# A change to a kernel

A Trainium2 kernel in Tile for eight cores. Each change is traced through the code before it is run; then its result is given, and at the end why.

## The inputs

From the reference program:

~~~python
kernel_name = 'mk_xattn_ffn_d1_seqx_r4_b8bc81'
~~~

The reference program's inputs, by name, type and shape, before any split over the cores:

~~~text
x: bfloat16 [8, 112, 1024]
ctx_4096: bfloat16 [8, 375, 1024]
L0_xattn_Wq: bfloat16 [1024, 4096]
L0_xattn_Wk: bfloat16 [1024, 512]
L0_xattn_Wv: bfloat16 [1024, 512]
L0_xattn_Wo: bfloat16 [4096, 1024]
L0_ffn_gate_w: bfloat16 [1024, 8]
L0_ffn_up_w: bfloat16 [1024, 2048]
L0_ffn_down_w: bfloat16 [2048, 1024]
L0_ffn_fc1_w: bfloat16 [1024, 512]
L0_ffn_fc2_w: bfloat16 [512, 1024]
L0_ffn_expert_w: bfloat16 [512, 512]
L0_ffn_ln_gamma: bfloat16 [1024]
L0_ffn_ln_beta: bfloat16 [1024]
~~~

## The kernel

This version passes the check below.

~~~python
import contextlib
import ml_dtypes
import numpy as np
import concourse.bass as bass
import concourse.tile as tile
from concourse import mybir
from concourse.libnrt import (
    PhysicalAddress,
    TRN2_NUM_CORES_PER_NODE,
    get_dma_mask_from_physical,
    logical_to_physical_core_id,
)
from concourse.kernels.custom_comms.operand import DstId, remote_transfer
BF = mybir.dt.bfloat16
F32 = mybir.dt.float32
ACTF = mybir.ActivationFunctionType
ALU = mybir.AluOpType
AX = mybir.AxisListType
D = 1024
NT = 112
NC_ = 375
KV = NT + NC_
KVP = 512
H2 = NT // 2
EPS = 1e-5
XPAD = 384
LAP = XPAD - NC_
CN = (128, 128, 128, KV - XPAD)
NDT = 20
def input_shard_spec():
    pair = ("core_a", "core_b")
    return {
        "x": (pair, None, None),
        "ctx_4096": (pair, None, None),
        "L0_xattn_Wq": (None, "hbm"),
        "L0_xattn_Wk": (None, "hbm"),
        "L0_xattn_Wv": (None, "hbm"),
        "L0_xattn_Wo": ("hbm", None),
    }
def _arm_info(arm):
    rank = arm.logical % 8
    first = arm.logical - rank
    phys = [
        logical_to_physical_core_id(
            (first + r) % TRN2_NUM_CORES_PER_NODE, arm.node_id_4, trn_type="TRN2"
        )
        for r in range(8)
    ]
    return rank, phys
def _engines(ps, pd, n=16):
    mask = get_dma_mask_from_physical(ps, pd)
    mine = [e for e in range(16) if mask >> e & 1][:n]
    return sum(1 << e for e in mine), len(mine)
def kernel(tc, ins, outs):
    nc = tc.nc
    x_in, ctx_in = ins["x"], ins["ctx_4096"]
    wq_in, wk_in, wv_in, wo_in = (ins["L0_xattn_" + n] for n in ("Wq", "Wk", "Wv", "Wo"))
    f = {n: ins["L0_ffn_" + n] for n in ("gate_w", "up_w", "down_w", "fc1_w", "fc2_w", "expert_w", "ln_gamma", "ln_beta")}
    out = outs[0]
    ET = mybir.EngineType
    ident_d = nc.inline_tensor(np.eye(128).astype(ml_dtypes.bfloat16), name="ident_table")
    nc.scalar.preload_act_table_set("natural_log_exp_and_others")
    with (
        tc.sbuf_pool(name="w", bufs=1) as wp,
        tc.sbuf_pool(name="work", bufs=2) as sp,
        tc.psum_pool(name="psc", bufs=2) as p_sc,
        tc.psum_pool(name="ppt", bufs=2) as p_pt,
        tc.psum_pool(name="pav", bufs=1) as p_av,
        tc.psum_pool(name="pmm", bufs=3) as p_mm,
        tc.tile_pool(name="dram", bufs=1, space=bass.MemoryType.DRAM) as dp,
    ):
        def pers(name, shape, dt=BF, tag=None):
            return wp.tile(shape, dt, name=name, tag=tag or name)
        ident = pers("ident", [128, 128])
        ones = pers("ones", [128, 128])
        onesm = pers("onesm", [128, 128])
        xin = pers("xin", [NT, 2, D])
        wkv = pers("wkv", [128, 2, 8, 256], tag="WKV")
        wk, wv = wkv[:, 0], wkv[:, 1]
        wq = [pers("wq0", [128, 8, 1024], tag="W1"), pers("wq1", [128, 8, 1024], tag="W2")]
        wo = [pers("wo0", [128, 16, 512]), pers("wo1", [128, 16, 512])]
        up = [pers("up0", [128, 8, 1024]), pers("up1", [128, 8, 1024])]
        hTb = [pers("hT0", [128, 8, XPAD], tag="HT0"), pers("hT1", [128, 8, XPAD + 16])]
        ctxs = [[(0, 128), (128, 128), (256, NC_ - 256)],
                [(0, 128 - LAP), (128 - LAP, 128), (256 - LAP, 128)]]
        hT = [[h[:, :, o + a:o + a + n] for a, n in cx] for h, o, cx in zip(hTb, (0, LAP), ctxs)]
        xT = pers("xT", [128, 8, 2, NT])
        q0 = pers("q0", [128, 2, 8, NT])
        q1 = pers("q1", [128, 2, 2, 8, H2])
        kT = [pers("kT_0", [128, 2, KV]), pers("kT_1", [128, 2, KV])]
        v = [pers("v_0", [128, 4, 256]), pers("v_1", [128, 4, 256])]
        a0 = pers("a0", [128, 16, NT])
        a1 = pers("a1", [128, 2, 2, 8, H2])
        part = [pers(f"part{t}", [128, 8, H2]) for t in range(2)]
        recv = [pers(f"recv{t}", [128, 8, H2]) for t in range(2)]
        own0 = pers("own0", [128, 8, H2], F32)
        probs = [pers(f"probs{i}", [128, KVP]) for i in range(6)]
        gamma = pers("gamma", [H2, D])
        beta = pers("beta", [H2, D])
        epst = pers("epst", [128, 1], F32)
        gate = pers("gate", [128, 8, 8])
        exw = pers("exw", [128, 4, 512])
        HALVES, WHOLE = [slice(0, 512), slice(512, D)], [slice(0, D)]
        groups = [(0, 0, H2, WHOLE), (1, 0, H2, HALVES)]
        gath = [[dp.tile([8, g[2], p.stop - p.start], BF, name=f"gath{i}{j}") for j, p in enumerate(g[3])]
                for i, g in enumerate(groups)]
        dma = nc.sync.dma_start
        wkr = wk_in.rearrange("(k p) n -> p k n", p=128)
        adma = nc.scalar.dma_start
        rows = ctx_in.rearrange("b s d -> (b s) d")
        def ctx_load(b, c):
            r0 = c * 128 + b * (2 * NC_ - XPAD)
            nc.sync.dma_start_transpose(out=hTb[b][:, :, c * 128:(c + 1) * 128], in_=rows[r0:r0 + 128, :])
        ctx_load(0, 0)
        adma(out=wk, in_=wkr)
        pid = nc.sync.partition_id()
        own = (pid & 1) * H2
        oth = H2 - own
        dma(out=xin[0:H2], in_=x_in[:, bass.ds(oth, H2), :].rearrange("b s d -> s b d"))
        dma(out=xin[H2:NT], in_=x_in[:, bass.ds(own, H2), :].rearrange("b s d -> s b d"))
        ctx_load(0, 1)
        ctx_load(0, 2)
        ctx_load(1, 0)
        dma(out=ident[:], in_=ident_d[:])
        dma(out=wv, in_=wv_in.rearrange("(k p) n -> p k n", p=128))
        ctx_load(1, 1)
        ctx_load(1, 2)
        pid_a = nc.scalar.partition_id()
        wqv = wq_in.rearrange("(k p) n -> p k n", p=128)
        for i in range(4):
            dma(out=wq[0][:, :, i * 256:(i + 1) * 256], in_=wqv[:, :, i * 256:(i + 1) * 256])
        nc.vector.memset(probs[0][:], 0.0)
        nc.gpsimd.memset(epst[:], EPS)
        nc.gpsimd.memset(ones[:], 1.0)
        nc.gpsimd.memset(onesm[:], 1.0 / D)
        for t in probs[1:]:
            nc.gpsimd.memset(t[:, KV:KVP], 0.0)
        mm = nc.tensor.matmul
        def rstd_of(mv, n):
            rstd = sp.tile([n, 1], F32, name="rstd", tag="rstd")
            nc.scalar.activation(rstd[:], mv[:, 1:2], ACTF.Ln, bias=epst[0:n], scale=1.0)
            nc.scalar.activation(rstd[:], rstd[:], ACTF.Exp, scale=-0.5)
            return rstd
        def aggr(st, n):
            mv = sp.tile([n, 2], F32, name="mv", tag="mv")
            nc.vector.bn_aggr(mv[:], st[:].rearrange("p a b -> p (a b)"))
            return mv
        xn, ln1 = [], {}
        def ln1_stats(b):
            st = sp.tile([NT, 2, 6], F32, name="st", tag="bnst")
            for i in range(2):
                nc.vector.bn_stats(st[:, i, :], xin[:, b, i * 512:(i + 1) * 512])
            ln1[b] = aggr(st, NT)
        def ln1_stats_act(b):
            junk = sp.tile([NT, D], BF, name="junk", tag="xn", bufs=3)
            sums = sp.tile([NT, 2], F32, name="sums", tag="sums")
            nc.scalar.activation(junk[:], xin[:, b, :], ACTF.Copy, accum_out=sums[:, 0:1])
            nc.scalar.activation(junk[:], xin[:, b, :], ACTF.Square, accum_out=sums[:, 1:2])
            mv = sp.tile([NT, 2], F32, name="mv", tag="mv")
            sq = sp.tile([NT, 1], F32, name="msq", tag="msq")
            nc.vector.tensor_scalar(mv[:], sums[:], 1.0 / D, None, op0=ALU.mult)
            nc.vector.tensor_tensor(sq[:], mv[:, 0:1], mv[:, 0:1], op=ALU.mult)
            nc.vector.tensor_tensor(mv[:, 1:2], mv[:, 1:2], sq[:], op=ALU.subtract)
            nc.vector.tensor_scalar(mv[:, 1:2], mv[:, 1:2], 0.0, None, op0=ALU.max)
            ln1[b] = mv
        def ln1_norm(b):
            mv = ln1[b]
            rstd = rstd_of(mv, NT)
            t = sp.tile([NT, D], BF, name=f"xn{b}", tag="xn", bufs=3)
            nc.vector.tensor_scalar(t[:], xin[:, b, :], mv[:, 0:1], rstd[:], op0=ALU.subtract, op1=ALU.mult)
            xn.append(t)
        evac_turn = [0]
        early = [True]
        def evac(dst, src):
            evac_turn[0] ^= 1
            if evac_turn[0] or early[0]:
                nc.scalar.copy(dst, src)
            else:
                nc.vector.tensor_copy(dst, src)
        def x_transpose(b):
            def go():
                ps = p_mm.tile([128, 8, 128], BF, name="tps", tag="mm")
                for k in range(8):
                    nc.tensor.transpose(ps[:, k, 0:NT], xn[b][:, k * 128:(k + 1) * 128], ident[0:NT, 0:NT])
                if b == 0:
                    nc.vector.tensor_copy(xT[:, :, b, :], ps[:, :, 0:NT])
                    nc.vector.tensor_copy(hTb[0][:, :, NC_:XPAD], ps[:, :, 0:LAP])
                else:
                    nc.scalar.copy(xT[:, :, b, :], ps[:, :, 0:NT])
                    nc.scalar.copy(hTb[1][:, :, XPAD:XPAD + LAP], ps[:, :, 0:LAP])
            return go
        def k_ctx(b, c):
            def go():
                ps = p_mm.tile([128, 2, 128], F32, name="kps", tag="mm")
                a, n = ctxs[b][c]
                for h in range(2):
                    for k in range(8):
                        mm(ps[:, h, 0:n], wk[:, k, h * 128:(h + 1) * 128], hT[b][c][:, k, :], start=(k == 0), stop=(k == 7))
                evac(kT[b][:, :, a:a + n], ps[:, :, 0:n])
            return go
        def k_x(h):
            def go():
                ps = p_mm.tile([128, 2, NT], F32, name="kxps", tag="mm")
                for k in range(8):
                    mm(ps[:].rearrange("p b n -> p (b n)"), wk[:, k, h * 128:(h + 1) * 128],
                       xT[:, k].rearrange("p b n -> p (b n)"), start=(k == 0), stop=(k == 7))
                nc.vector.tensor_copy(kT[0][:, h, NC_:KV], ps[:, 0, :])
                nc.scalar.copy(kT[1][:, h, NC_:KV], ps[:, 1, :])
            return go
        def v_proj(b, c):
            def go():
                ps = p_mm.tile([128, 512], F32, name="vps", tag="mm")
                n = CN[c]
                for k in range(8):
                    if c == 3:
                        lhs = xT[:, k, b, NT - n:NT]
                    else:
                        lhs = hTb[b][:, k, b * LAP + c * 128:b * LAP + (c + 1) * 128]
                    mm(ps[0:n, 0:256], lhs, wv[:, k, :], start=(k == 0), stop=(k == 7))
                evac(v[b][0:n, c, :], ps[0:n, 0:256])
            return go
        SC = float(1.0 / np.sqrt(128.0))
        def q_proj(kv, g):
            def go():
                ps = p_mm.tile([128, 2, 2, NT], F32, name="qps", tag="mm")
                for i in range(2):
                    for k in range(8):
                        mm(ps[:, i].rearrange("p b n -> p (b n)"), wq[kv][:, k, (g + i) * 128:(g + i + 1) * 128],
                           xT[:, k].rearrange("p b n -> p (b n)"), start=(k == 0), stop=(k == 7))
                nc.vector.tensor_scalar(q0[:, kv, g:g + 2, :], ps[:, :, 0, :], SC, None, op0=ALU.mult)
                nc.scalar.mul(
                    q1[:, kv, :, g:g + 2, :].rearrange("p t g n -> p g t n"),
                    ps[:, :, 1, :].rearrange("p g (t n) -> p g t n", t=2), SC)
            return go
        def q_early(g):
            def go():
                ps = p_mm.tile([128, 2, 168], F32, name="qps", tag="mm")
                for i in range(2):
                    for k in range(8):
                        mm(ps[:, i], wq[1][:, k, (g + i) * 128:(g + i + 1) * 128],
                           xT[:, k].rearrange("p b n -> p (b n)")[:, 0:168], start=(k == 0), stop=(k == 7))
                nc.vector.tensor_scalar(q0[:, 1, g:g + 2, :], ps[:, :, 0:NT], SC, None, op0=ALU.mult)
                nc.scalar.mul(q1[:, 1, 0, g:g + 2, :], ps[:, :, NT:168], SC)
            return go
        def q_late(g):
            def go():
                ps = p_mm.tile([128, 4, H2], F32, name="qps", tag="mm")
                for i in range(4):
                    for k in range(8):
                        mm(ps[:, i], wq[1][:, k, (g + i) * 128:(g + i + 1) * 128], xT[:, k, 1, H2:NT],
                           start=(k == 0), stop=(k == 7))
                nc.scalar.mul(q1[:, 1, 1, g:g + 4, :], ps[:], SC)
            return go
        chunks = []
        for kv in range(2):
            qf = q0[:, kv].rearrange("p g n -> p (g n)")
            af = a0[:, kv * 8:(kv + 1) * 8, :].rearrange("p g n -> p (g n)")
            for j in range(7):
                chunks.append((0, kv, 128, qf[:, j * 128:(j + 1) * 128], af[:, j * 128:(j + 1) * 128]))
        for js in (range(4), range(4, 7)):
            for kv in range(2):
                qf = q1[:, kv].rearrange("p t g n -> p (t g n)")
                af = a1[:, kv].rearrange("p t g n -> p (t g n)")
                for j in js:
                    chunks.append((1, kv, 128, qf[:, j * 128:(j + 1) * 128], af[:, j * 128:(j + 1) * 128]))
        NCH = len(chunks)
        state, sums_of = {}, {}
        ris = pers("ris", [128, NCH], F32)
        def stage_s(i):
            b, kv, m, q, _ = chunks[i]
            ps = p_sc.tile([128, 512], F32, name="sps", tag="sc")
            mm(ps[0:m, 0:KV], q, kT[b][:, kv, :], start=True, stop=True)
            nm = sp.tile([128, 1], F32, name="nm", tag="nm", bufs=4)
            nc.vector.tensor_reduce(nm[0:m], ps[0:m, 0:KV], axis=AX.X, op=ALU.max, negate=True)
            pr = probs[i % 6]
            rs = sp.tile([128, 1], F32, name="rs", tag="rs", bufs=4)
            nc.scalar.activation(pr[0:m, 0:KV], ps[0:m, 0:KV], ACTF.Exp, bias=nm[0:m], scale=1.0, accum_out=rs[0:m])
            ri = ris[:, i:i + 1]
            nc.vector.reciprocal(ri[0:m], rs[0:m])
            sums_of[i] = ri
            if i < NDT:
                nc.vector.tensor_scalar(pr[:, 0:KV], pr[:, 0:KV], ri, None, op0=ALU.mult)
                pt = sp.tile([128, 4, 128], BF, name="ptd", tag="ptd", bufs=5)
                nc.sync.dma_start_transpose(out=pt[:], in_=pr[:])
                state[i] = pt
                return
            dg = sp.tile([128, 128], BF, name="dg", tag="dg", bufs=4)
            nc.vector.tensor_scalar(dg[0:m, 0:m], ident[0:m, 0:m], ri[0:m], None, op0=ALU.mult)
            state[i] = (pr, dg)
        def stage_t(i):
            b, kv, m, _, _ = chunks[i]
            pr, dg = state.pop(i)
            ps = p_pt.tile([128, 4, 128], F32, name="ptps", tag="pt")
            for c in range(4):
                mm(ps[:, c, 0:m], pr[0:m, c * 128:(c + 1) * 128], dg[0:m, 0:m], start=True, stop=True)
            pt = sp.tile([128, 4, 128], BF, name="pt", tag="pt", bufs=3)
            nc.scalar.copy(pt[:, :, 0:m], ps[:, :, 0:m])
            state[i] = pt
        def stage_v(i):
            b, kv, m, _, dst = chunks[i]
            pt = state.pop(i)
            pl, tg = (p_av, "av") if i >= NDT or i % 3 == 0 else (p_pt, "pt") if i < NDT - 2 else (p_mm, "mm")
            ps = pl.tile([128, 128], F32, name="avps", tag=tg)
            for c in range(4):
                n = CN[c]
                mm(ps[:, 0:m], v[b][0:n, c, kv * 128:(kv + 1) * 128], pt[0:n, c, 0:m], start=(c == 0), stop=(c == 3))
            if i < NDT:
                nc.scalar.copy(dst, ps[:, 0:m])
            else:
                nc.vector.tensor_copy(dst, ps[:, 0:m])
        wo_t = {}
        def wo_both(c):
            def go():
                if c % 4 == 0:
                    wo_t[0] = p_mm.tile([128, 4, NT], F32, name="wops", tag="mm")
                ps = wo_t[0]
                for h in range(16):
                    mm(ps[:, c % 4, :], wo[c // 4][:, h, (c % 4) * 128:(c % 4 + 1) * 128], a0[:, h, :],
                       start=(h == 0), stop=False, skip_group_check=True)
                mm(ps[:, c % 4, H2:NT], xin[:, 0, c * 128:(c + 1) * 128], ident[0:NT, H2:NT],
                   start=False, stop=True, skip_group_check=True)
                if c % 4 == 3:
                    nc.vector.tensor_copy(part[0][:, c - 3:c + 1, :], ps[:, :, 0:H2])
                    nc.scalar.copy(own0[:, c - 3:c + 1, :], ps[:, :, H2:NT])
            return go
        def wo_peer(c):
            def go():
                if c == 0:
                    wo_t[1] = p_mm.tile([128, 8, H2], F32, name="wop", tag="mm")
                ps = wo_t[1]
                for h in range(16):
                    mm(ps[:, c, :], wo[c // 4][:, h, (c % 4) * 128:(c % 4 + 1) * 128], a1[:, h // 8, 0, h % 8, :],
                       start=(h == 0), stop=(h == 15))
                if c == 7:
                    evac(part[1][:], ps[:])
            return go
        ffn = {0: {}, 1: {}}
        ffw = {}
        def wo_own(cs, hs):
            def go():
                if 2 not in wo_t:
                    wo_t[2] = p_mm.tile([128, 8, H2], F32, name="woo", tag="mm")
                ps = wo_t[2]
                for c in cs:
                    for h in hs:
                        mm(ps[:, c, :], wo[c // 4][:, h, (c % 4) * 128:(c % 4 + 1) * 128], a1[:, h // 8, 1, h % 8, :],
                           start=(h == 0 and c == 0), stop=False, skip_group_check=True)
                    if 15 in hs:
                        mm(ps[:, c, :], xin[:, 1, c * 128:(c + 1) * 128], ident[0:NT, H2:NT],
                           start=False, stop=True, skip_group_check=True)
                if 15 in hs and 7 in cs:
                    S = ffn[1]
                    S["x2"] = sp.tile([128, 8, H2], BF, name="x2", tag="x2")
                    S["sq"] = sp.tile([128, 8, H2], BF, name="sq", tag="sq")
                    nc.vector.tensor_tensor(S["x2"][:], ps[:], recv[1][:], op=ALU.add)
                    nc.vector.tensor_tensor(S["sq"][:], S["x2"][:], S["x2"][:], op=ALU.mult)
            return go
        def x2_first():
            S = ffn[0]
            S["x2"] = sp.tile([128, 8, H2], BF, name="x2", tag="x2")
            S["sq"] = sp.tile([128, 8, H2], BF, name="sq", tag="sq")
            nc.gpsimd.tensor_tensor(S["x2"][:], own0[:], recv[0][:], op=ALU.add)
            nc.vector.tensor_tensor(S["sq"][:], S["x2"][:], S["x2"][:], op=ALU.mult)
        def ln2(t):
            S = ffn[t]
            def go():
                ps = p_mm.tile([128, 2, H2], F32, name="lnps", tag="mm")
                for i, s in enumerate((S["x2"], S["sq"])):
                    for k in range(8):
                        mm(ps[:, i, :], onesm[:], s[:, k, :], start=(k == 0), stop=(k == 7))
                mean = sp.tile([128, H2], F32, name="mean", tag="mean")
                var = sp.tile([128, H2], F32, name="var", tag="var")
                yc = sp.tile([128, 8, H2], F32, name="yc", tag="yc", bufs=1)
                nc.vector.tensor_copy(mean[:], ps[:, 0, :])
                nc.vector.tensor_tensor(var[:], mean[:], mean[:], op=ALU.mult)
                nc.vector.tensor_tensor(var[:], ps[:, 1, :], var[:], op=ALU.subtract)
                nc.vector.tensor_scalar(var[:], var[:], 0.0, None, op0=ALU.max)
                nc.scalar.activation(var[:], var[:], ACTF.Ln, bias=epst[:], scale=1.0)
                nc.scalar.activation(var[:], var[:], ACTF.Exp, scale=-0.5)
                nc.vector.tensor_tensor(yc[:], S["x2"][:], mean[:].unsqueeze(1).to_broadcast([128, 8, H2]), op=ALU.subtract)
                S["yT"] = sp.tile([128, 8, H2], BF, name="yT", tag="yT")
                nc.vector.tensor_tensor(S["yT"][:], yc[:], var[:].unsqueeze(1).to_broadcast([128, 8, H2]), op=ALU.mult)
            return go
        tail = [{} for _ in groups]
        def x2_rows(gi):
            t, lo, n, _ = groups[gi]
            G = tail[gi]
            def unit(i):
                def go():
                    if "xb" not in G:
                        G["xb"] = sp.tile([n, D], BF, name="xb", tag="xn", bufs=3)
                    late = gi == len(groups) - 1 and i == 1
                    pl, tg = (p_pt, "pt") if late else (p_sc, "sc")
                    ps = pl.tile([n, 512], F32, name="x2ps", tag=tg)
                    for c in range(4):
                        mm(ps[:, c * 128:(c + 1) * 128], ffn[t]["x2"][:, i * 4 + c, lo:lo + n], ident[:], start=True, stop=True)
                    xb = G["xb"][:, HALVES[i]]
                    if late:
                        nc.scalar.copy(xb, ps[:])
                        nc.gpsimd.tensor_tensor(xb, xb, beta[0:n, HALVES[i]], op=ALU.add)
                    else:
                        nc.vector.tensor_tensor(xb, ps[:], beta[0:n, HALVES[i]], op=ALU.add)
                return go
            return [unit(i) for i in range(2)]
        def ffn_units(t):
            S = ffn[t]
            def gate_u():
                ps = p_mm.tile([H2, 8], F32, name="gps", tag="mm")
                for k in range(8):
                    mm(ps[:], S["yT"][:, k, :], gate[:, k, :], start=(k == 0), stop=(k == 7))
                top = sp.tile([H2, 8], F32, name="top", tag="top")
                nc.vector.max(top[:], ps[:])
                rw = sp.tile([H2, 1], F32, name="rw", tag="rw")
                nc.vector.tensor_tensor(rw[:], top[:, 0:1], top[:, 1:2], op=ALU.add)
                dg = sp.tile([H2, H2], BF, name="rwd", tag="rwd")
                nc.vector.tensor_scalar(dg[:], ident[0:H2, 0:H2], rw[:], None, op0=ALU.mult)
                S["dg"] = dg
            def fc1_u():
                ps = p_mm.tile([128, 4, H2], F32, name="f1ps", tag="mm")
                for m in range(4):
                    for k in range(8):
                        mm(ps[:, m, :], ffw["fc1"][:, k, m * 128:(m + 1) * 128], S["yT"][:, k, :], start=(k == 0), stop=(k == 7))
                z = sp.tile([128, 4, H2], BF, name="z", tag="z")
                nc.scalar.copy(z[:], ps[:])
                S["z"] = z
            hid = S["hid"] = sp.tile([128, 16, H2], BF, name="hid", tag="hid")
            def up_u(j):
                def go():
                    ps = p_mm.tile([128, 4, H2], F32, name="ups", tag="mm")
                    for m in range(4):
                        for k in range(8):
                            lo = (j % 2) * 512 + m * 128
                            mm(ps[:, m, :], up[j // 2][:, k, lo:lo + 128], S["yT"][:, k, :],
                               start=(k == 0), stop=(k == 7))
                    r = sp.tile([128, 4, H2], BF, name="relu", tag="relu")
                    nc.scalar.activation(r[:], ps[:], ACTF.Relu)
                    nc.vector.tensor_tensor(hid[:, j * 4:(j + 1) * 4, :], r[:], r[:], op=ALU.mult)
                return go
            def bc_u():
                ps = p_mm.tile([128, H2], F32, name="bcps", tag="mm")
                mm(ps[:], ones[0:H2, :], S["dg"][:], start=True, stop=True)
                bc = sp.tile([128, H2], F32, name="bc", tag="bc")
                nc.vector.tensor_copy(bc[:], ps[:])
                S["bc"] = bc
            def ex_u():
                ps = p_mm.tile([128, 4, H2], F32, name="exps", tag="mm")
                for m in range(4):
                    for k in range(4):
                        mm(ps[:, m, :], exw[:, k, m * 128:(m + 1) * 128], S["z"][:, k, :], start=(k == 0), stop=(k == 3))
                e = sp.tile([128, 4, H2], BF, name="ex", tag="ex")
                nc.vector.tensor_tensor(e[:], ps[:], S["bc"][:].unsqueeze(1).to_broadcast([128, 4, H2]), op=ALU.mult)
                S["ex"] = e
            return dict(gate=gate_u, fc1=fc1_u, up=[up_u(j) for j in range(4)], bc=bc_u, ex=ex_u)
        def tail_units(gi):
            t, lo, n, _ = groups[gi]
            S, G = ffn[t], tail[gi]
            last = gi == len(groups) - 1
            pool, tag = (p_sc, "sc") if gi == 1 else (p_pt, "pt")
            def down_u(c):
                def go(middle=None):
                    q = c // 2
                    if c % 2 == 0 or last and c == 7:
                        G["dps"] = p_mm.tile([128, 2, n], F32, name="dps", tag="mm")
                    ps = G["dps"]
                    for i in range(16):
                        if i == 8 and middle:
                            middle()
                        mm(ps[:, c % 2, :], ffw[f"down{c // 4}"][:, i, (c % 4) * 128:(c % 4 + 1) * 128], S["hid"][:, i, lo:lo + n],
                           start=(i == 0), stop=False)
                    for i in range(4):
                        mm(ps[:, c % 2, :], ffw["fc2"][:, i, c * 128:(c + 1) * 128], S["ex"][:, i, lo:lo + n], start=False, stop=(i == 3))
                    if last and c >= 6:
                        if c == 6:
                            G["sT", q] = sp.tile([128, 2, n], BF, name="sT", tag="sT", bufs=4)
                            nc.scalar.copy(G["sT", q][:, 0, :], ps[:, 0, :])
                        else:
                            nc.vector.tensor_copy(G["sT", q][:, 1, :], ps[:, 1, :])
                    elif c % 2:
                        sT = sp.tile([128, 2, n], BF, name="sT", tag="sT", bufs=4)
                        nc.scalar.copy(sT[:], ps[:])
                        G["sT", q] = sT
                return go
            if last:
                where = [(0, 512), (512, 384), (896, 128)]
            else:
                where = [(0, 512), (512, 512)]
            def back_u(j):
                c0, w = where[j]
                def go():
                    if j == 0:
                        G["st"] = sp.tile([n, len(where), 6], F32, name="fst", tag=f"fst{gi}")
                    pl, tg = (p_av, "av") if last and j == 2 else (pool, tag)
                    ps = G["fin", j] = pl.tile([n, 512], F32, name="finps", tag=tg)
                    for c in range(c0 // 128, (c0 + w) // 128):
                        mm(ps[:, c * 128 - c0:(c + 1) * 128 - c0], G["sT", c // 2][:, c % 2, :], ident[:], start=True, stop=True)
                    nc.vector.bn_stats(G["st"][:, j, :], ps[:, 0:w])
                return go
            def fin_u():
                mv = aggr(G["st"], n)
                rstd = rstd_of(mv, n)
                nmr = sp.tile([n, 1], F32, name="nmr", tag="nmr")
                u = sp.tile([n, D], BF, name="u", tag="nrm")
                r = G["res"] = sp.tile([n, D], BF, name="res", tag="res")
                if last:
                    lo, hi = HALVES
                    ngm = sp.tile([n, 1], F32, name="ngm", tag="ngm")
                    quarters = [slice(0, 256), slice(256, 512)]
                    for i, c in enumerate(quarters):
                        nc.vector.scalar_tensor_tensor(u[:, c], G["fin", 0][:, c], mv[:, 0:1], gamma[0:n, c], op0=ALU.subtract, op1=ALU.mult)
                        if i == 0:
                            nc.vector.tensor_scalar(ngm[:], mv[:, 0:1], -1.0, None, op0=ALU.mult)
                    nc.scalar.activation(nmr[:], ngm[:], ACTF.Identity, scale=rstd[:])
                    (c1, w1), (c2, w2) = where[1:]
                    nc.scalar.activation(u[:, c1:c1 + w1], G["fin", 1][:, 0:w1], ACTF.Identity, bias=nmr[:], scale=rstd[:])
                    nc.scalar.activation(u[:, c2:c2 + w2], G["fin", 2][:, 0:w2], ACTF.Identity, bias=nmr[:], scale=rstd[:])
                    for c in quarters:
                        nc.vector.tensor_scalar(u[:, c], u[:, c], rstd[:], None, op0=ALU.mult)
                    for c in quarters:
                        nc.vector.tensor_tensor(r[:, c], u[:, c], G["xb"][:, c], op=ALU.add)
                    nc.vector.tensor_tensor(u[:, hi], u[:, hi], gamma[0:n, hi], op=ALU.mult)
                    nc.vector.tensor_tensor(r[:, hi], u[:, hi], G["xb"][:, hi], op=ALU.add)
                else:
                    nc.vector.scalar_tensor_tensor(nmr[:], mv[:, 0:1], -1.0, rstd[:], op0=ALU.mult, op1=ALU.mult)
                    for i, h in enumerate(HALVES):
                        nc.scalar.activation(u[:, h], G["fin", i][:], ACTF.Identity, bias=nmr[:], scale=rstd[:])
                    for i, h in enumerate(HALVES):
                        e = nc.vector if i else nc.gpsimd
                        e.tensor_tensor(u[:, h], u[:, h], gamma[0:n, h], op=ALU.mult)
                        e.tensor_tensor(r[:, h], u[:, h], G["xb"][:, h], op=ALU.add)
            return [down_u(c) for c in range(8)], [back_u(j) for j in range(len(where))], fin_u
        GROUPS = [list(range(8))]
        POOL = [mybir.EngineType.Pool]
        NARMS = 4 * TRN2_NUM_CORES_PER_NODE
        coll = contextlib.ExitStack()
        cc = []
        def open_collective():
            cc.append(coll.enter_context(tc.collective(
                replica_groups=GROUPS, shared_outs=[r[:] for r in recv] + [g[:] for gt in gath for g in gt], sems=6)))
        def send_peer(t):
            tcc = cc[0]
            for arm in tc.SwitchCoreId(POOL, n=NARMS):
                rank, phys = _arm_info(arm)
                pd = phys[rank ^ 1]
                mask, n = _engines(phys[rank], pd)
                pa = PhysicalAddress.from_phys(pd)
                tcc.remote_dma_fused([remote_transfer(
                    dst_ids=[DstId(rid=arm.pa.rid, pnc=pa.pnc)], dma_engine_mask=mask,
                    remote_sem=tcc.sems[t].sem, src=part[t][:].rearrange("p a b -> p (a b)"),
                    dst=recv[t][:].rearrange("p a b -> p (a b)"))])
                tcc.wait_inc(tcc.sems[t], n, acquire=[recv[t][:]])
        def send_out(gi):
            tcc = cc[0]
            t, lo, n, pieces = groups[gi]
            res = tail[gi]["res"]
            for arm in tc.SwitchCoreId(POOL, n=NARMS):
                rank, phys = _arm_info(arm)
                for i, p in enumerate(pieces):
                    sem = tcc.sems[2 + gi + i]
                    if rank == 0:
                        total = sum(_engines(phys[r], phys[0])[1] for r in range(1, 8))
                        tcc.wait_inc(sem, total, acquire=[gath[gi][i][:]])
                    else:
                        mask, ne = _engines(phys[rank], phys[0])
                        pa = PhysicalAddress.from_phys(phys[0])
                        tcc.remote_dma_fused([remote_transfer(
                            dst_ids=[DstId(rid=arm.pa.rid, pnc=pa.pnc)], dma_engine_mask=mask,
                            remote_sem=sem.sem, src=res[:, p], dst=gath[gi][i][rank, :, :])])
            (nc.gpsimd if gi else nc.sync).dma_start(out=out[t, lo:lo + n, :], in_=res[:])
            ov = out[:].rearrange("(k b) s d -> b k s d", b=2)
            for i, p in enumerate(pieces):
                gv = gath[gi][i][:].rearrange("(k h) s d -> h k s d", h=2)
                nc.sync.dma_start(out=ov[t, :, H2 + lo:H2 + lo + n, p], in_=gv[1], cond=(pid == 0))
                if gi == 0:
                    nc.sync.dma_start(out=ov[t, 1:4, lo:lo + n, p], in_=gv[0, 1:4], cond=(pid == 0))
                else:
                    nc.scalar.dma_start(out=ov[t, 1:4, lo:lo + n, p], in_=gv[0, 1:4], cond=(pid_a == 0))
        with tc.manual_schedule(engines={ET.PE, ET.Activation, ET.DVE, ET.SP}):
            wps = p_mm.tile([128, 512], F32, name="wps", tag="mm")
            def warm(n):
                for _ in range(n):
                    mm(wps[:], probs[0][:, 0:128], probs[0][:], start=True, stop=True)
            warm(10)
            ln1_stats(0)
            k_ctx(0, 0)()
            ln1_stats_act(1)
            ln1_norm(0)
            ln1_norm(1)
            warm(3)
            k_ctx(0, 1)()
            k_ctx(0, 2)()
            k_ctx(1, 0)()
            x_transpose(0)()
            x_transpose(1)()
            v_proj(0, 0)()
            v_proj(0, 1)()
            pieces = []
            def later(tile_, rows_, cols, src):
                def go(after=None, pool=False):
                    t, view = tile_(), src()
                    dst = t[:, rows_, cols]
                    if after is not None:
                        (nc.gpsimd if pool else nc.vector).tensor_copy(dst[0:1, 0, 0:1], after)
                    (nc.gpsimd.dma_start if pool else dma)(out=dst, in_=view)
                pieces.append(go)
            def made(name, shape, tag):
                if name not in ffw:
                    ffw[name] = pers(name, shape, tag=tag)
                return ffw[name]
            def weight(tile_, src, nk, step, col0, ncol):
                for k in range(0, nk, step):
                    later(tile_, slice(k, k + step), slice(0, ncol),
                          lambda k=k: src.rearrange("(k p) n -> p k n", p=128)[:, k:k + step, col0:col0 + ncol])
            for i in range(4):
                later(lambda: wq[1], slice(0, 8), slice(i * 256, (i + 1) * 256),
                      lambda i=i: wqv[:, :, 1024 + i * 256:1024 + (i + 1) * 256])
            for i in range(2):
                weight(lambda i=i: wo[i], wo_in, 16, 2, i * 512, 512)
            weight(lambda: made("fc1", [128, 8, 512], "HT0"), f["fc1_w"], 8, 2, 0, 512)
            weight(lambda: gate, f["gate_w"], 8, 8, 0, 8)
            for i in range(2):
                weight(lambda i=i: up[i], f["up_w"], 8, 1, i * 1024, 1024)
            weight(lambda: exw, f["expert_w"], 4, 2, 0, 512)
            weight(lambda: made("down0", [128, 16, 512], "W1"), f["down_w"], 16, 2, 0, 512)
            weight(lambda: made("fc2", [128, 4, 1024], "WKV"), f["fc2_w"], 4, 1, 0, 1024)
            for i in range(2):
                for k in (0, 8):
                    later(lambda: made("down1", [128, 16, 512], "W2"), slice(k, k + 8), slice(i * 256, (i + 1) * 256),
                          lambda i=i, k=k: f["down_w"].rearrange("(k p) n -> p k n", p=128)[:, k:k + 8, 512 + i * 256:768 + i * 256])
            for p in pieces[:4]:
                p()
            del pieces[:4]
            early[0] = False
            for h in range(2):
                k_x(h)()
            v_proj(0, 2)()
            v_proj(0, 3)()
            for g in range(0, 4, 2):
                q_proj(0, g)()
        with tc.manual_schedule(engines={ET.PE, ET.SP, ET.Pool}):
            B0 = 14
            fills = {i: [] for i in range(NCH + 3)}
            def spread(units, lo, hi):
                n = hi - lo
                for j, u in enumerate(units):
                    fills[lo + j * n // len(units)].append(u)
            f0 = ffn_units(0)
            f1 = ffn_units(1)
            spread([q_proj(0, 4), q_proj(0, 6), q_early(0), q_early(2), k_ctx(1, 1), q_early(4), k_ctx(1, 2),
                    q_early(6)] + [v_proj(1, c) for c in range(4)], 0, 18)
            fills[18] += [q_late(0)]
            spread([wo_both(c) for c in range(8)] + [q_late(4)], 19, 25)
            spread([wo_peer(c) for c in range(8)], 25, 30)
            fills[29] += [ln2(0)]
            fills[30] += [wo_own(range(4), range(13))]
            for s in range(NCH + 3):
                if s < NCH:
                    stage_s(s)
                fl = fills[s]
                for u in fl[:len(fl) // 2]:
                    u()
                if NDT <= s - 2 < NCH:
                    stage_t(s - 2)
                for u in fl[len(fl) // 2:]:
                    u()
                if 0 <= s - 5 < NDT:
                    stage_v(s - 5)
                if NDT <= s - 3 < NCH:
                    stage_v(s - 3)
                for _ in range(1 if s < NDT and s % 2 == 0 or NDT <= s < NDT + 5 else 2):
                    if s < NDT:
                        pieces.pop(0)(sums_of[s][0:1], pool=True)
                    elif s < NCH:
                        pieces.pop(0)(sums_of[s][0:1])
                    else:
                        pieces.pop(0)(chunks[s - 3][4][0:1, 0:1])
                if s == 24:
                    dma(out=gamma[:], in_=f["ln_gamma"][:].unsqueeze(0).to_broadcast([H2, D]))
                    dma(out=beta[:], in_=f["ln_beta"][:].unsqueeze(0).to_broadcast([H2, D]))
                if s == NDT + 2:
                    settled = sp.tile([128, 1], BF, name="settled", tag="settled", bufs=1)
                    nc.gpsimd.tensor_copy(settled[:], chunks[NDT - 3][4][:, 127:128])
                    open_collective()
                if s == NDT + 4:
                    send_peer(0)
                    x2_first()
                if s == 30:
                    send_peer(1)
        with tc.manual_schedule(engines={ET.PE}):
            wo_own(range(4, 8), range(13))()
            wo_own(range(8), range(13, 16))()
            f0["fc1"]()
            f0["gate"]()
            for p in pieces:
                p(ffn[1]["x2"][0:1, 0, 0:1])
            f0["up"][0]()
            f0["up"][1]()
            ln2(1)()
            for u in (f0["up"][2], f0["up"][3], f0["bc"], f0["ex"], *x2_rows(0)):
                u()
            dn, bk, fin = tail_units(0)
            dn[0]()
            dn[1]()
            f1["gate"]()
            f1["fc1"]()
            f1["up"][0]()
            dn[2]()
            dn[3]()
            f1["bc"]()
            dn[4]()
            bk[0]()
            for c in range(5, 8):
                dn[c]()
            f1["up"][1]()
            bk[1]()
            f1["up"][2]()
            f1["up"][3]()
            f1["ex"]()
            xr = x2_rows(1)
            xr[0]()
            dn, bk, fin1 = tail_units(1)
            dn[0]()
            fin()
            send_out(0)
            for c in range(1, 5):
                dn[c]()
            bk[0]()
            dn[5]()
            dn[6]()
            dn[7](middle=bk[1])
            xr[1]()
            bk[2]()
        with tc.manual_schedule(engines={ET.PE, ET.Activation, ET.DVE}):
            fin1()
        with tc.manual_schedule(engines={ET.PE}):
            send_out(1)
            coll.close()
~~~

## The check

Each version is built for the chip and then run in the instruction-level simulator with its race detector on. The run must end, and the outputs must be finite and agree with the reference within bounds. A version can fail by a data race, a semaphore race, a deadlock, NaN or inf, wrong values, a read of memory that it has not written, or a refusal by the build. The simulator fills memory that was never written with NaN and refuses most reads of bytes that still belong to an earlier tile. Tile gives a tile its slot at its first write; tiles of one tag take their slots in the order in which the code first writes them, while other ready work may be reordered; a deadlock over slots is found when the kernel is built.

## Change 1, to the kernel above

~~~diff
--- before.py
+++ after.py
@@ -113,16 +113,16 @@
             nc.sync.dma_start_transpose(out=hTb[b][:, :, c * 128:(c + 1) * 128], in_=rows[r0:r0 + 128, :])
         ctx_load(0, 0)
         adma(out=wk, in_=wkr)
+        ctx_load(0, 1)
+        ctx_load(0, 2)
+        dma(out=wv, in_=wv_in.rearrange("(k p) n -> p k n", p=128))
         pid = nc.sync.partition_id()
         own = (pid & 1) * H2
         oth = H2 - own
         dma(out=xin[0:H2], in_=x_in[:, bass.ds(oth, H2), :].rearrange("b s d -> s b d"))
         dma(out=xin[H2:NT], in_=x_in[:, bass.ds(own, H2), :].rearrange("b s d -> s b d"))
-        ctx_load(0, 1)
-        ctx_load(0, 2)
         ctx_load(1, 0)
         dma(out=ident[:], in_=ident_d[:])
-        dma(out=wv, in_=wv_in.rearrange("(k p) n -> p k n", p=128))
         ctx_load(1, 1)
         ctx_load(1, 2)
         pid_a = nc.scalar.partition_id()
@@ -151,18 +151,6 @@
             for i in range(2):
                 nc.vector.bn_stats(st[:, i, :], xin[:, b, i * 512:(i + 1) * 512])
             ln1[b] = aggr(st, NT)
-        def ln1_stats_act(b):
-            junk = sp.tile([NT, D], BF, name="junk", tag="xn", bufs=3)
-            sums = sp.tile([NT, 2], F32, name="sums", tag="sums")
-            nc.scalar.activation(junk[:], xin[:, b, :], ACTF.Copy, accum_out=sums[:, 0:1])
-            nc.scalar.activation(junk[:], xin[:, b, :], ACTF.Square, accum_out=sums[:, 1:2])
-            mv = sp.tile([NT, 2], F32, name="mv", tag="mv")
-            sq = sp.tile([NT, 1], F32, name="msq", tag="msq")
-            nc.vector.tensor_scalar(mv[:], sums[:], 1.0 / D, None, op0=ALU.mult)
-            nc.vector.tensor_tensor(sq[:], mv[:, 0:1], mv[:, 0:1], op=ALU.mult)
-            nc.vector.tensor_tensor(mv[:, 1:2], mv[:, 1:2], sq[:], op=ALU.subtract)
-            nc.vector.tensor_scalar(mv[:, 1:2], mv[:, 1:2], 0.0, None, op0=ALU.max)
-            ln1[b] = mv
         def ln1_norm(b):
             mv = ln1[b]
             rstd = rstd_of(mv, NT)
@@ -580,19 +568,22 @@
                 for _ in range(n):
                     mm(wps[:], probs[0][:, 0:128], probs[0][:], start=True, stop=True)
             warm(10)
+            k_ctx(0, 0)()
+            k_ctx(0, 1)()
+            k_ctx(0, 2)()
+            warm(1)
+            v_proj(0, 0)()
+            v_proj(0, 1)()
             ln1_stats(0)
-            k_ctx(0, 0)()
-            ln1_stats_act(1)
+            ln1_stats(1)
             ln1_norm(0)
             ln1_norm(1)
-            warm(3)
-            k_ctx(0, 1)()
-            k_ctx(0, 2)()
             k_ctx(1, 0)()
+            k_ctx(1, 1)()
+            v_proj(1, 0)()
             x_transpose(0)()
             x_transpose(1)()
-            v_proj(0, 0)()
-            v_proj(0, 1)()
+            v_proj(1, 1)()
             pieces = []
             def later(tile_, rows_, cols, src):
                 def go(after=None, pool=False):
@@ -645,8 +636,8 @@
                     fills[lo + j * n // len(units)].append(u)
             f0 = ffn_units(0)
             f1 = ffn_units(1)
-            spread([q_proj(0, 4), q_proj(0, 6), q_early(0), q_early(2), k_ctx(1, 1), q_early(4), k_ctx(1, 2),
-                    q_early(6)] + [v_proj(1, c) for c in range(4)], 0, 18)
+            spread([q_proj(0, 4), q_proj(0, 6), q_early(0), q_early(2), q_early(4), k_ctx(1, 2),
+                    q_early(6)] + [v_proj(1, 2), v_proj(1, 3)], 0, 18)
             fills[18] += [q_late(0)]
             spread([wo_both(c) for c in range(8)] + [q_late(4)], 19, 25)
             spread([wo_peer(c) for c in range(8)], 25, 30)
~~~

### Trace

1. Hunks in order.
 - Hunk 1: the SP queue order of the preload DMAs; `ctx_load(0, 1)`, `ctx_load(0, 2)` and the `wv` load move ahead of `partition_id` and the `xin` loads. Buffers hTb[0], wkv[:, 1], xin.
 - Hunk 2: `ln1_stats_act` is removed, with tags "sums" and "msq" and one use of tag "xn".
 - Hunk 3: the first scheduled block is reordered; `warm(3)` becomes `warm(1)` after three `k_ctx`; `ln1_stats(1)` is now on DVE; `k_ctx(1, 1)`, `v_proj(1, 0)`, `v_proj(1, 1)` arrive. Tag "mm" (3 banks), kT, v, tags "bnst" and "mv".
 - Hunk 4: the first `spread` list falls from 12 units to 9 over the same range 0 to 18. q0, q1, kT[1], v[1].

2. Hunk 1: does a moved DMA lose a producer? The transposes write hTb[0][:, :, 128:384] from `rows`, and `wv` goes to the half of wkv that `wk` does not use. `own` and `oth` are still computed before the two xin DMAs that use them. `cond=(pid == 0)` comes much later. All context transposes remain on `nc.sync`, one stream, so the two-stream corruption that the Trainium skill's DMA page describes is not newly created. Closed.

3. Hunk 2: what went with the block? Its junk tile held one of three "xn" slots. Now xn0, xn1 and xb take the three, and the second xb takes a slot released after the x transposes. `ln1[1]` is now set by `ln1[b] = aggr(st, NT)`, with the same [112, 2] F32 layout of mean and variance that `ln1_norm` reads. "bnst" and "mv" have two slots for two tiles each. Nothing is missing.

4. Hunk 3, PSUM: wps takes one "mm" bank at `warm(10)`, k_ctx(0,0) the second, k_ctx(0,1) the third. k_ctx(0,2) needs a fourth tile while wps lives on to `warm(1)`, which is later on PE. Does this lock? Slots come from a free pool on release: the first k_ctx bank is released when `evac` copies it to kT[0], which is on Activation since `early[0]` is True. That copy waits for nothing later on PE. So k_ctx(0,2) takes that bank, and `warm(1)` then frees wps. No cycle appears under free-pool allocation.

5. Hunk 3, data for b=0. k_ctx(0,2) reads hTb[0] columns 256 to 374, from ctx_load(0,2). v_proj(0,0) and v_proj(0,1) read 0 to 255. The x columns 375 to 383 are read only by `v_proj(0, 2)()`, which still follows `x_transpose(0)()`.

6. Hunk 3, data for b=1. LAP is 9. k_ctx(1,1) reads columns 128 to 255, loaded by ctx_load(1,1). v_proj(1,0) reads 9 to 136, v_proj(1,1) reads 137 to 264; both lie below 384, where `hTb[1][:, :, XPAD:XPAD + LAP]` receives x. All come from the three loads. Could the fixed engine order stall? DVE runs both statistics, then norm 0, which waits for the two rstd activations; those follow the v_proj evacuations on Activation, and these wait only on PE matmuls already issued. No loop.

7. `evac_turn`: previously six calls while early, now nine, so the later Activation/DVE alternation flips. Both engines may read PSUM and write bf16 SBUF, so the change is one of engine only.

8. Hunk 4: where do the units land? `fills[lo + j * n // len(units)]` with lo=0, n=18, len 9 gives 2j: q_proj(0,4) at 0, q_proj(0,6) at 2, q_early(0) at 4, q_early(2) at 6, q_early(4) at 8, k_ctx(1,2) at 10, q_early(6) at 12, v_proj(1,2) at 14, v_proj(1,3) at 16. In the old list q_early(6) had j=7 of 12, so 7*18//12 = 10.

9. Are the kv=0 chunks served in time? Chunk j reads flat columns 128j to 128j+127 with 112 per head. Chunk 3 (384 to 511) reaches head 4, written in step 0. Chunk 4 (512 to 639) reads heads 4 and 5, also from step 0. Chunk 5 (640 to 767) reaches head 6, written in step 2. Chunk 6 reads heads 6 and 7. Satisfied.

10. kv=1 chunks are i = 7 to 13. i=7 (heads 0, 1) is after step 4; i=8 (heads 1, 2) after step 6; i=9 (heads 2, 3) likewise; i=10 (heads 3, 4) and i=11 (heads 4, 5) after step 8. i=12 has j=5, columns 640 to 767: head 5 ends at column 671, so 672 to 767 belong to head 6. Head 6 is written only by `nc.vector.tensor_scalar(q0[:, 1, g:g + 2, :], ps[:, :, 0:NT], ...)` in q_early(6), at step 12.

11. Which comes first within step 12? The loop calls `stage_s(s)` first. Then `fl[:len(fl) // 2]` with one unit is `fl[:0]`, empty, and `fl[0:]` runs after the stage_t test. So the matmul `mm(ps[0:m, 0:KV], q, kT[b][:, kv, :], ...)` for chunk 12 precedes q_early(6) in the code. PE is in the manual schedule, so it issues in that order. Dependencies follow code order too: the later write to q0 is ordered after this read, so nothing pulls it forward.

12. Does anything else write those bytes? q0 is a persistent tile of its own tag, with no memset. `q_proj` is called with kv=0 only, and `q_late` writes only q1. So 96 of the 128 query columns of chunk 12, on all 128 partitions, are unwritten when the matmul loads them.

13. The other units of hunk 4: k_ctx(1,2) at 10 precedes chunk 14, the first reader of kT[1]. v_proj(1,3) at 16 precedes stage_v(14) at step 19. fc2, which takes tag "WKV", is written well after step 16. No further trouble there.

14. Ranking: the PSUM question of step 4 closes with the `evac` copy of k_ctx(0,0). Step 11 is certain on every schedule: chunk 12 reads head 6 of q0[:, 1] before any write. The read is ordered with the later write, so it is not a race; unwritten bytes reach the PE as NaN fill. The forecast is a read of never-written memory, whose downstream symptom would be NaN in chunk 12's scores.

Verdict before the run: it reads memory that it has not written, or goes out of bounds (chance of passing: 3 in 100).

### Result

The version read memory that it had not written, or went out of bounds.

~~~text
concourse.bass_interp.WorkerFailure: Worker process crashed during simulation: 1 (exit code 1), 2 (exit code 1), 3 (exit code 1), 4 (exit code 1), 5 (exit code 1), 6 (exit code 1), 7 (exit code 1), 8 (exit code 1)
Worker 1 raised RuntimeError: Attempt to read data for sbuf tensor q0_129 (id: 20) accessed memory that's partially uninitialized
(The other workers' errors are in this exception's `raised`, and on stderr.)
~~~

## Trying a fix

Step 11 found it, with steps 10 and 12: `q0_129` is `q0`, and "partially uninitialized" fits the 96 unwritten columns of chunk 12; all eight workers share this code. `q_early(6)` must precede `stage_s(12)`, so it trades places with `k_ctx(1, 2)`, which only chunk 14 needs.

~~~diff
--- before.py
+++ after.py
@@ -637,6 +637,6 @@
             f0 = ffn_units(0)
             f1 = ffn_units(1)
-            spread([q_proj(0, 4), q_proj(0, 6), q_early(0), q_early(2), q_early(4), k_ctx(1, 2),
-                    q_early(6)] + [v_proj(1, 2), v_proj(1, 3)], 0, 18)
+            spread([q_proj(0, 4), q_proj(0, 6), q_early(0), q_early(2), q_early(4), q_early(6),
+                    k_ctx(1, 2)] + [v_proj(1, 2), v_proj(1, 3)], 0, 18)
             fills[18] += [q_late(0)]
             spread([wo_both(c) for c in range(8)] + [q_late(4)], 19, 25)
~~~

`q_early(6)` now lands at step 10, so heads 6 and 7 are written before chunks 12 and 13 read them. `k_ctx(1, 2)` lands at step 12, before chunk 14. `q_late(0)` at step 18 still precedes chunk 21, and `v_proj(1, 3)` at 16 precedes `stage_v(14)`. The list keeps nine units and the same "mm" tiles. A second fault behind the first is the remaining risk, and a small one. Chance of passing: 93 in 100.

The patched version passed the check.

The pass confirms that issuing `q_early(6)` before `stage_s(12)` removes the unwritten read; the patched version was not run on a chip. The patch cures the fault and gives up two steps of lead for `k_ctx(1, 2)`. Appending `q_early(6)` to `fills[11]` would also be early enough. "which only chunk 14 needs" is false: chunks 14 to 27 all read `kT[1]`, and chunk 14 is the first.

## Why change 1 failed

The deciding rule, that every unit in `fills[s]` follows `stage_s(s)`, comes from the loop of the code. Before the change twelve units shared the range, which put `q_early(6)` at step 10, ahead of chunk 12.

A chip's result would be wrong too (not run): the code makes chunk 12 compute scores from whatever `q0` held, not head 6's queries.

The trace in hindsight. The forecast was right. Steps 8, 10 and 11 decided it, and their numbers hold on recount, as do the six and nine evacuations of step 7.

Step 7 is false in part, in "the later Activation/DVE alternation flips": only `v_proj(0, 2)`, `v_proj(0, 3)` and `v_proj(1, 1)` change engine, from calls 7, 8 and 12 of `evac` to calls 10, 11 and 9. `k_ctx(1, 2)` goes from call 10 to call 12, `v_proj(1, 2)` and `v_proj(1, 3)` stay calls 13 and 14, and so these keep their engines. Step 3 counts two "mv" tiles, which holds for the first block only: `fin_u` makes one more for each of the two groups, after `ln1_norm` has used the first two.

Step 14 is false in "unwritten bytes reach the PE as NaN fill": the message shows the simulator refusing the read, so no NaN reached the matmul.

The message confirms the unwritten read of step 14; that it is ordered, and so no race, rests on the code. The patched version's pass supports the closings of steps 2 to 7, whose lines it keeps. Step 13 placed `k_ctx(1, 2)` at 10; the repair moves it to 12, still in time. Step 4 rested partly on an assumed free-pool release, and the pass shows that no deadlock arose there.

To carry over. When units are removed from, added to or reordered in a list that is spread proportionally over steps, recompute each unit's step and compare it with the first step whose chunk columns, head by head, read its output, including whether the reader runs before the fills of that step.
